# A change to a kernel

A Trainium2 kernel in raw Bass. Each change is traced through the code before it is run; then its result is given, and at the end why.

## The inputs

From the reference program:

~~~python
kernel_name = 'mk_conv_attn_hybrid_d4_conv_nhwc384_r4_16881e'
~~~

The reference program's inputs, by name, type and shape:

~~~text
x: float32 [16, 16, 16, 96]
L0_conv_ln1_w: float32 [96]
L0_conv_ln1_b: float32 [96]
L0_conv_qkv_w: float32 [96, 288]
L0_conv_qkv_b: float32 [288]
L0_conv_proj_w: float32 [96, 96]
L0_conv_proj_b: float32 [96]
L0_conv_rpb_table: float32 [225, 12]
L0_conv_ln2_w: float32 [96]
L0_conv_ln2_b: float32 [96]
L0_conv_mlp_w1: float32 [96, 384]
L0_conv_mlp_b1: float32 [384]
L0_conv_mlp_w2: float32 [384, 96]
L0_conv_mlp_b2: float32 [96]
L1_conv_n1_g: float32 [96]
L1_conv_n1_b: float32 [96]
L1_conv_w_in: float32 [96, 192]
L1_conv_b_in: float32 [192]
L1_conv_k_conv: float32 [3, 3, 1, 192]
L1_conv_on_g: float32 [192]
L1_conv_on_b: float32 [192]
L1_conv_w_out: float32 [192, 96]
L1_conv_b_out: float32 [96]
L1_conv_n2_g: float32 [96]
L1_conv_n2_b: float32 [96]
L1_conv_w1: float32 [96, 384]
L1_conv_b1: float32 [384]
L1_conv_w2: float32 [384, 96]
L1_conv_b2: float32 [96]
L2_attn_Wqkv: float32 [96, 1152]
L2_attn_Wproj: float32 [384, 96]
L2_attn_bproj: float32 [96]
L2_ffn_W1: float32 [384, 96]
L2_ffn_b1: float32 [384]
L2_ffn_W2: float32 [96, 384]
L2_ffn_b2: float32 [96]
L3_attn_Wk: float32 [96, 96]
L3_attn_Wq: float32 [96, 96]
L3_attn_Wv: float32 [96, 96]
L3_attn_Wp: float32 [96, 96]
L3_attn_bp: float32 [96]
L3_ffn_gate_w: float32 [96, 4]
L3_ffn_gate_b: float32 [4]
L3_ffn_w1: float32 [4, 96, 384]
L3_ffn_b1: float32 [4, 384]
L3_ffn_w2: float32 [4, 384, 96]
L3_ffn_b2: float32 [4, 96]
~~~

## The kernel

This version passes the check below. Parts that the changes do not touch are left out, as marked.

~~~python
from contextlib import ExitStack
import numpy as np
import concourse.bass as bass
from concourse import mybir
F32 = mybir.dt.float32
BF16 = mybir.dt.bfloat16
ALU = mybir.AluOpType
ACT = mybir.ActivationFunctionType
AX = mybir.AxisListType
P = 128
IMAGES = 16
SIDE = 16
TOK = SIDE * SIDE
# ... lines 14 to 30 left out
GT = 2 * GIMG
# ... lines 32 to 50 left out
    def sb(self, name, shape, dt=F32, ctx=None):
        return (ctx or self.ctx).enter_context(self.nc.sbuf_tensor(name, shape, dt))
# ... lines 53 to 71 left out
def keep_warm(pe, k, out, times=1):
    n = out.shape[-1] // P
    for _ in range(times):
        pe.matmul(out.rearrange("p (a c) -> p a c", c=P), k.identb[:], k.causal[:, None, :].broadcast_to([P, n, P]),
                  start=True, stop=True, skip_group_check=True)
# ... lines 77 to 80 left out
def normalise(pool, k, s, n, count, y, bias, free, tiles=None):
# ... lines 82 to 91 left out
    after(pool, s["T"], free)
# ... lines 93 to 114 left out
        last = dve.bn_stats(k.stats[:, t, :], k.X[:, bass.ds(n * count + t, 1), :])
    last.then_inc(s["bn"], 1)
    alone(dve, k)
    dve.wait_ge(s["bn"], n + 1)
    for t in range(count):
        last = dve.bn_aggr(k.aggr[:, t, :], k.stats[:, t, :])
    last.then_inc(s["ag"], 1)
    dve.wait_ge(s["ag"], n + 1)
    dve.tensor_copy(tiles_of(k.MV, n * count, count), k.aggr[:, 0:count, :]).then_inc(s["mv"], 1)
def add_and_stats(dve, k, s, n, count, new, replace=False):
    add_new(dve, k, s, n, count, new, replace)
# ... lines 126 to 132 stand in the diff
    s = k.sems("set", "x0 x1 x2 x3 w wr pad ones bv bvwp bp cst bias bn ag mv")
    sb = k.sb
    k.X = sb("X", [P, TILES, C])
    k.MV = sb("MV", [P, TILES, 2])
    k.ident = sb("ident", [P, P])
    k.identb = sb("identb", [P, P], BF16)
    k.causal = sb("causal", [P, P], BF16)
    k.eps = sb("eps", [P, 8, 1])
    k.minus_half = sb("minus_half", [P, 8, 1])
# ... lines 142 to 147 left out
    k.hT = [sb(f"hT{i}", [C, 512]) for i in range(2)]
    loads, table_loads = [], []
    def weight(name, shape, src, dst=None):
        t = sb(name, shape)
        loads.append((t[:] if dst is None else dst(t), src))
        return t
    def column(name, src):
        return weight(name, [src.shape[0], 1], src[:, None])
    def row(name, src):
        return weight(name, [P, src.shape[0]], src[None, :].broadcast_to([P, src.shape[0]]))
    k.g1, k.b1 = column("w_g1", a["L0_conv_ln1_w"]), column("w_b1", a["L0_conv_ln1_b"])
    k.wqkv0 = weight("w_qkv0", [P, 3 * C], a["L0_conv_qkv_w"], lambda t: t[0:C, :])
# ... lines 160 to 163 left out
    k.wp0 = weight("w_p0", [C, C], a["L0_conv_proj_w"])
    bp0 = row("w_bp0", a["L0_conv_proj_b"])
    k.bp0 = sb("bp0", [P, C])
    k.headmask = weight("headmask", [C, H0 // 3], a["headmask"])
# ... lines 168 to 176 left out
    def mlp(p, g, b, w1, b1, w2, b2):
        return dict(g=column(p + "g", g), b=column(p + "b", b), w1=weight(p + "w1", [C, HID], w1),
                    b1=weight(p + "b1", [P, KH], b1.rearrange("(k p) -> p k", p=P)),
                    w2=weight(p + "w2", [P, KH, C], w2.rearrange("(k p) c -> p k c", p=P)), b2=row(p + "b2", b2))
    stage = weight("causal_f", [P, P], a["causal"])
# ... lines 182 to 187 left out
    k.win = weight("w_in", [C, CI], a["L1_conv_w_in"])
    k.bin = weight("b_in", [C, 2], a["L1_conv_b_in"].rearrange("(j p) -> p j", p=C))
# ... lines 190 to 192 left out
    k.ong = weight("on_g", [C, 2], a["L1_conv_on_g"].rearrange("(j p) -> p j", p=C))
    k.onb = weight("on_b", [C, 2], a["L1_conv_on_b"].rearrange("(j p) -> p j", p=C))
    k.wout = weight("w_out", [C, 2, C], a["L1_conv_w_out"].rearrange("(j p) c -> p j c", p=C))
    k.bout = row("b_out", a["L1_conv_b_out"])
    k.perm = weight("perm", [P, P], a["perm"])
    k.mixer = weight("mixer", [P, 2, TOK], a["mixer"].rearrange("(j p) t -> p j t", p=P))
# ... lines 199 to 202 left out
    for part, t in enumerate((k.wq2, k.wk2)):
        for p in range(PAIRS2):
            base = part * H2 * D2 + p * 2 * D2
            loads.append((t[:, p, :, 0:D2], a["L2_attn_Wqkv"][:, base:base + 2 * D2].rearrange("c (h d) -> c h d", h=2)))
    k.wv2 = weight("w_v2", [C, H2 * D2], a["L2_attn_Wqkv"][:, 2 * H2 * D2:3 * H2 * D2])
# ... lines 208 to 212 left out
    k.ones2 = weight("ones2", [P, 1], a["ones2"])
    k.bp2 = row("w_bp2", a["L2_attn_bproj"])
    k.fb1 = weight("f_b1", [P, KH], a["L2_ffn_b1"].rearrange("(k p) -> p k", p=P))
    k.fb2 = row("f_b2", a["L2_ffn_b2"])
    k.wqv3, k.wk3 = sb("w_qv3", [C, H3, 2 * D3]), sb("w_k3", [C, H3, 2 * D3])
    loads.append((k.wqv3[:, :, 0:D3], a["L3_attn_Wq"].rearrange("c (g d) -> c g d", d=D3)))
    loads.append((k.wqv3[:, :, D3:2 * D3], a["L3_attn_Wv"].rearrange("c (g d) -> c g d", d=D3)))
    loads.append((k.wk3[:, :, 0:D3], a["L3_attn_Wk"].rearrange("c (g d) -> c g d", d=D3)))
    k.wp3 = sb("w_p3", [P, H3, C])
# ... lines 222 to 228 stand in the diff
    k.ew1 = weight("e_w1", [C, EXPERTS, HID], a["L3_ffn_w1"].rearrange("e c h -> c e h"))
    k.eb1 = weight("e_b1", [P, EXPERTS, KH], a["L3_ffn_b1"].rearrange("e (k p) -> p e k", p=P))
    k.ew2 = weight("e_w2", [P, EXPERTS, KH, C], a["L3_ffn_w2"].rearrange("e (k p) c -> p e k c", p=P))
    k.eb2 = weight("e_b2", [P, EXPERTS, C], a["L3_ffn_b2"][None, :, :].broadcast_to([P, EXPERTS, C]))
    k.lower = weight("lower", [P, EXPERTS, EXPERTS], a["lower"][None, :, :].broadcast_to([P, EXPERTS, EXPERTS]))
    k.g76, k.g19 = HID // GROUPS, C // GROUPS
    k.less1, k.less2 = sb("f_less1", [k.g76, GROUPS, C]), sb("f_less2", [k.g19, GROUPS, HID])
    k.part = sb("f_part", [P, 2, GROUPS])
    k.mean = sb("f_mean", [P, 2, GROUPS])
    k.f1 = weight("f_w1", [k.g76, GROUPS, C], a["L2_ffn_W1"][0:GROUPS * k.g76, :].rearrange("(g o) c -> o g c", g=GROUPS))
    k.f2 = weight("f_w2", [k.g19, GROUPS, HID], a["L2_ffn_W2"][0:GROUPS * k.g19, :].rearrange("(g o) c -> o g c", g=GROUPS))
# ... lines 240 to 250 left out
    def gpsimd(pool):
# ... lines 252 to 261 left out
        yield
        pool.wait_ge(s["wr"], 16 * len(table_loads))
        pool.tensor_copy(k.bias0[:].rearrange("p h k -> p k h"), bias0r[:, ::-1, :]).then_inc(s["bias"], 1)
        yield
# ... lines 266 to 278 left out
    def vector(dve):
        dve.memset(k.wqkv0[C:P, :], 0.0).then_inc(s["pad"], 1)
        yield
# ... lines 282 to 285 left out
        yield
# ... lines 287 to 290 left out
        last = dve.bn_stats(k.stats[:, t, :], k.X[:, 2 * i + t, None, :])
# ... lines 292 to 294 left out
        last = dve.bn_aggr(k.aggr[:, t, :], k.stats[:, t, :])
# ... lines 296 to 299 left out
def window_attention(k, bank, begin):
    nc = k.nc
    s = k.sems("wa", LN_SEMS + "late init pad bq T hT qk q kx vp v sc add mx sub exp pt pte av rec a oT oTe pj")
    with ExitStack() as ctx:
        def sb(name, shape, dt=F32):
            return k.sb("wa_" + name, shape, dt, ctx)
# ... lines 306 to 316 left out
        rec = sb("rec", [P, H0 // 2, 2, 1])
        A = [sb(f"a{i}", [P, 2, C]) for i in range(2)]
        AT = sb("at", [C, TOK])
        scale = float(D0) ** -0.5
        with nc.Block() as block:
# ... lines 322 to 328 left out
            def _(pool):
                run = begin.gpsimd(pool)
                next(run)
                def norm(n):
                    pool.wait_ge(k.sem["set"]["mv"], n + 1)
                    if n == 0:
                        pool.wait_ge(k.sem["set"]["bp"], 1)
                    normalise(pool, k, s, n, 2, k.Y[n % 2][:, 0:2, :], k.bp0, n - 1, 0 if n == 0 else None)
                norm(0)
                pool.tensor_scalar(bqs[:], k.bq0[:], scale, 0.0, ALU.mult, ALU.add).then_inc(s["bq"], 1)
                norm(1)
                next(run)
                norm(2)
                for u in range(HALVES):
# ... lines 343 to 345 left out
                    if u % 2 == 0 and u // 2 + 3 < IMAGES:
                        norm(u // 2 + 3)
# ... lines 348 to 350 left out
            def _(pe):
                def tokens_t(n):
# ... lines 353 to 357 left out
                    last.then_inc(s["T"], 1)
                def queries_keys(n):
                    pe.wait_ge(s["hT"], n + 1)
# ... lines 361 to 369 left out
                def scores(u):
# ... lines 371 to 381 left out
                    last.then_inc(s["sc"], 1)
                def probs_t(u, b):
                    pe.wait_ge(s["exp"], u + 1)
# ... lines 385 to 390 left out
                def attend(u):
# ... lines 392 to 401 left out
                    last.then_inc(s["av"], 1)
                def outputs_t(n):
                    pe.wait_ge(s["a"], 2 * n + 2)
                    pe.wait_ge(s["hT"], min(n + 5, IMAGES))
# ... lines 406 to 408 left out
                def project(n):
# ... lines 410 to 412 left out
                    last.then_inc(s["pj"], 1)
                begin.tensor(pe)
                keep_warm(pe, k, bank[3][:], 16)
                pe.wait_ge(s["pad"], 1)
                pe.wait_ge(k.sem["set"]["pad"], 1)
# ... lines 418 to 438 left out
            def _(act):
# ... lines 440 to 444 left out
                def exps(u):
                    act.wait_ge(s["sub"], u + 1)
                    act.activation(S[u % 4][:], S[u % 4][:], ACT.Exp).then_inc(s["exp"], 1)
# ... lines 448 to 451 left out
                def tokens(n):
                    act.wait_ge(s["T"], n + 1)
                    after(act, s["vp"], n - 1)
                    act.activation(h2[n % 2][0:C], bank[0][0:C, 0:TOK].rearrange("p (v k) -> p v k", v=4)[:, :, None, :].broadcast_to([C, 4, 2, WTOK]),
                                   ACT.Identity, bias=k.b1[:], scale=k.g1[:]).then_inc(s["hT"], 1)
# ... lines 457 to 470 left out
                act.wait_ge(s["pad"], 1)
# ... lines 472 to 488 left out
            def _(dve):
                def heads_out(u):
                    n, t = u // 2, u % 2
                    dve.wait_ge(s["av"], u + 1)
# ... lines 493 to 495 left out
                    dve.reciprocal(rec[:], o[:, :, 16:18, None]).then_inc(s["rec"], 1)
                    dve.wait_ge(s["rec"], u + 1)
                    dve.tensor_tensor(A[n % 2][:, t, :].rearrange("p (j i d) -> p j i d", j=H0 // 2, i=2),
                                      o[:, :, 0:16].rearrange("p j (i d) -> p j i d", i=2),
                                      rec[:].broadcast_to([P, H0 // 2, 2, D0]), ALU.mult).then_inc(s["a"], 1)
                def residual(n):
                    dve.wait_ge(s["pj"], n + 1)
# ... lines 503 to 510 left out
                def biased_scores(u):
                    x = S[u % 4]
                    dve.wait_ge(s["sc"], u + 1)
# ... lines 514 to 520 left out
                run = begin.vector(dve)
# ... lines 522 to 524 left out
                last.then_inc(s["init"], 1)
                dve.wait_ge(s["init"], 1)
# ... lines 527 to 531 left out
                last.then_inc(s["pad"], 1)
# ... lines 533 to 547 left out
def mlp(k, bank, prefix, w):
    nc = k.nc
    s = k.sems(prefix, LN_SEMS + "T hT up gelu down")
    steps = TILES // 4
    with ExitStack() as ctx:
        G = [k.sb(f"{prefix}_G{i}", [P, KH, 512], F32, ctx) for i in range(2)]
        with nc.Block() as block:
# ... lines 555 to 562 left out
            def _(pe):
# ... lines 564 to 571 left out
                def body(n, slot, first):
# ... lines 573 to 576 left out
                    last.then_inc(s["T"], 1)
                    if not first:
                        down(n - 1, 1 - slot)
                    pe.wait_ge(s["hT"], n + 1)
                    after(pe, s["gelu"], KH * (n - 1))
                    for j in range(KH):
                        pe.matmul(bank[3 * slot + j][:], w["w1"][:, j * P:(j + 1) * P], k.hT[slot][:], start=True, stop=True).then_inc(s["up"], 1)
# ... lines 584 to 594 left out
            def _(dve):
# ... lines 596 to 599 left out
                def body(n, slot, first):
                    dve.wait_ge(s["T"], n + 1)
                    after(dve, s["up"], KH * (n - 1))
                    dve.tensor_scalar(k.hT[slot][:], bank[6][0:C, :], w["g"][:], w["b"][:], ALU.mult, ALU.add).then_inc(s["hT"], 1)
# ... lines 604 to 609 left out
def conv_mixer(k, bank):
    nc = k.nc
    s = k.sems("cm", LN_SEMS + "z T hT in p taps acc1 conv ct loc mix bn2 ag2 va2 rs2 z2 zT zTe out diag init")
    with ExitStack() as ctx:
        def sb(name, shape, dt=F32):
            return k.sb("cm_" + name, shape, dt, ctx)
# ... lines 616 to 624 left out
        with nc.Block() as block:
            @block.gpsimd
            def _(pool):
# ... lines 628 to 631 left out
                last.then_inc(s["init"], 1)
                pool.wait_ge(s["init"], 1)
# ... lines 634 to 642 left out
                def norm(n, slot):
                    normalise(pool, k, s, n, 2, k.Y[slot][:, 0:2, :], k.bout, n - 1)
# ... lines 645 to 654 left out
            def _(pe):
# ... lines 656 to 680 left out
                def tokens(n, slot):
# ... lines 682 to 685 left out
                    last.then_inc(s["T"], 1)
                def widen(n, slot):
                    pe.wait_ge(s["hT"], n + 1)
# ... lines 689 to 702 left out
                def conv_t(n, slot):
# ... lines 704 to 709 left out
                    last.then_inc(s["ct"], 1)
# ... lines 711 to 729 left out
            def _(act):
                act.wait_ge(s["init"], 1)
                def zt(n):
# ... lines 733 to 738 left out
                def tokens(n, slot):
                    act.wait_ge(s["T"], n + 1)
# ... lines 741 to 744 left out
                    last.then_inc(s["hT"], 1)
# ... lines 746 to 756 left out
                def body(n, slot, first, last):
# ... lines 758 to 766 left out
                    act.wait_ge(s["ct"], n + 1)
# ... lines 768 to 818 left out
def centre_weights(pool, k, s):
# ... lines 820 to 823 left out
    for i, (n, w, cols) in enumerate(((k.g76, k.f1, C), (k.g19, k.f2, HID))):
        pool.tensor_scalar(k.mean[:, i, :], k.mean[:, i, :], 1.0 / (n * cols), 0.0, ALU.mult, ALU.add).then_inc(s["mean"], 1)
    pool.wait_ge(s["mean"], 2)
    for i, (n, w, cols) in enumerate(((k.g76, k.f1, C), (k.g19, k.f2, HID))):
        pool.tensor_tensor(w[:], w[:], k.mean[0:n, i, :, None].broadcast_to([n, GROUPS, cols]), ALU.subtract).then_inc(s["centre"], 1)
        pool.wait_ge(s["centre"], i + 1)
def full_attention(k, bank):
    nc = k.nc
    s = k.sems("fa", LN_SEMS + "sum total mean centre less sign init pad T hT pj e sc nm zt aug st exp av otr rec nrm ote out")
    with ExitStack() as ctx:
        def sb(name, shape, dt=F32):
            return k.sb("fa_" + name, shape, dt, ctx)
        A = [sb(f"a{i}", [P, PAIRS2, TOK]) for i in range(2)]
        B = [sb(f"b{i}", [P, PAIRS2, TOK]) for i in range(2)]
        V = [sb(f"v{i}", [P, 2, H2, 64]) for i in range(2)]
        Z = [sb(f"z{i}", [P, 2, P]) for i in range(2)]
        E = [sb(f"e{i}", [P, 2, 2, TOK]) for i in range(2)]
# ... lines 841 to 846 left out
        UNITS = IMAGES * PAIRS2
        blocks1 = T1[:].rearrange("p (b d) -> p b d", d=32)
        blocks2 = T2[:].rearrange("p (b d) -> p b d", d=32)
        with nc.Block() as block:
            @block.gpsimd
            def _(pool):
# ... lines 853 to 855 left out
                last.then_inc(s["init"], 1)
                pool.wait_ge(s["init"], 1)
                for t in V:
                    last = pool.memset(t[:].rearrange("p c h (i d) -> p (c h i) d", i=2)[:, :, HALF:HALF + 1], 1.0)
                last.then_inc(s["init"], 1)
# ... lines 861 to 866 left out
            def _(pe):
                def scores(v):
# ... lines 869 to 877 left out
                    last.then_inc(s["sc"], 1)
                def maxima_t(v):
                    pe.wait_ge(s["nm"], v + 1)
                    for c in range(2):
                        last = pe.transpose(bank[2 * (v % 2) + c][:, 0:P], Z[v % 2][:, c, :], k.ident[:])
                    last.then_inc(s["zt"], 1)
                def shifted(v):
                    n, p, b = v // PAIRS2, v % PAIRS2, 2 * (v % 2)
                    pe.wait_ge(s["aug"], v + 1)
                    for c in range(2):
                        for i in range(2):
                            rows = slice(64 * i, 64 * i + 64)
                            last = pe.matmul(bank[b + i][:, c * TOK:(c + 1) * TOK], B[n % 2][rows, p, c * P:(c + 1) * P],
                                             A[n % 2][rows, p, :], start=True, stop=True)
                    last.then_inc(s["st"], 1)
                def values(v):
                    n, p = v // PAIRS2, v % PAIRS2
                    pe.wait_ge(s["exp"], v + 1)
# ... lines 896 to 902 left out
                    last.then_inc(s["av"], 1)
                def out(n):
                    pe.wait_ge(s["ote"], PAIRS2 * (n + 1))
                    pe.wait_ge(s["hT"], min(n + 3, IMAGES))
# ... lines 907 to 911 left out
                def tokens(m):
# ... lines 913 to 916 left out
                    last.then_inc(s["T"], 1)
                def project(m, j, b):
                    if j == 0:
                        pe.wait_ge(s["hT"], m + 1)
# ... lines 921 to 926 left out
                    last.then_inc(s["pj"], 1)
# ... lines 928 to 966 left out
            def _(act):
                def exps(v):
                    b = 2 * (v % 2)
                    act.wait_ge(s["st"], v + 1)
                    after(act, s["av"], v - 1)
                    act.activation(E[v % 2][:], k.banks[:, b:b + 2, :].rearrange("p i (c q) -> p i c q", c=2), ACT.Exp).then_inc(s["exp"], 1)
                def tokens(m):
                    act.wait_ge(s["T"], m + 1)
                    after(act, s["pj"], 6 * (m - 1))
                    act.activation(k.hT[m % 2][:, 0:TOK], bank[6][0:C, 0:TOK], ACT.Copy).then_inc(s["hT"], 1)
                def project(m, j, b):
                    act.wait_ge(s["pj"], 6 * m + j + 1)
# ... lines 979 to 981 left out
                    if j < 2:
                        act.activation(A[m % 2][:, pair, :], bank[b][:].rearrange("p (a b) -> p a b", a=2), ACT.Copy, scale=scale).then_inc(s["e"], 1)
                    elif j < 4:
                        act.activation(B[m % 2][:, pair, :], bank[b][:].rearrange("p (a b) -> p a b", a=2), ACT.Identity, bias=k.ones2[:]).then_inc(s["e"], 1)
# ... lines 986 to 990 left out
                act.wait_ge(s["init"], 2)
# ... lines 992 to 1013 left out
            def _(dve):
                def maxima(v):
                    b = 2 * (v % 2)
                    dve.wait_ge(s["sc"], v + 1)
                    after(dve, s["zt"], v - 1)
                    dve.tensor_reduce(Z[v % 2][:].rearrange("p c (i d) -> p i c d", i=2)[:, :, :, D2],
                                      k.banks[:, b:b + 2, :].rearrange("p i (c q) -> p i c q", c=2), AX.X, ALU.max, negate=True).then_inc(s["nm"], 1)
                def shift(v):
                    n, p, b = v // PAIRS2, v % PAIRS2, 2 * (v % 2)
                    q = A[n % 2][:, p, :].rearrange("p (c t) -> p c t", c=2)
                    dve.wait_ge(s["zt"], v + 1)
                    dve.tensor_tensor(q, q, k.banks[:, b:b + 2, 0:P], ALU.add).then_inc(s["aug"], 1)
                def pair_out(v):
                    n, p = v // PAIRS2, v % PAIRS2
                    dve.wait_ge(s["av"], v + 1)
                    after(dve, s["nrm"], v)
                    dve.transpose(T1[:], bank[4 + v % 2][:, 0:TOK]).then_inc(s["otr"], 1)
                    dve.wait_ge(s["otr"], v + 1)
                    dve.reciprocal(rc[:], blocks1[:, :, HALF:HALF + 1]).then_inc(s["rec"], 1)
                    dve.wait_ge(s["rec"], v + 1)
                    after(dve, s["ote"], v)
                    dve.tensor_tensor(blocks2[:, :, 0:HALF], blocks1[:, :, 0:HALF],
                                      rc[:].broadcast_to([P, TOK // 32, HALF]), ALU.mult).then_inc(s["nrm"], 1)
                    dve.wait_ge(s["nrm"], v + 1)
                    if p == 0:
                        after(dve, s["out"], n - 1)
                    dve.transpose(OT[n % 2][:, p, :], T2[:]).then_inc(s["ote"], 1)
# ... lines 1041 to 1054 left out
                last.then_inc(s["pad"], 1)
                dve.wait_ge(s["pad"], 1)
# ... lines 1057 to 1074 left out
def binary_ffn(k, bank, ctx, nxt):
    s = k.sem["bf"]
    def sb(name, shape, dt=F32):
        return k.sb("bf_" + name, shape, dt, ctx)
    w1T = sb("w1T", [C, HID])
    w2T = sb("w2T", [P, KH, C])
    hT = sb("hT", [C, GT * P])
# ... lines 1082 to 1094 left out
    def gpsimd(pool):
        run = nxt.gpsimd(pool)
# ... lines 1097 to 1104 left out
    def tensor(pe):
        def up(g):
            pe.wait_ge(s["hT"], g + 1)
            for j in range(KH):
                for i in range(2):
                    u = 2 * j + i
                    after(pe, s["h"], 6 * g + u - 3)
                    pe.matmul(bank[2 + u % 4][:, 0:half], w1T[:, j * P:(j + 1) * P], hT[:, i * half:(i + 1) * half], start=True, stop=True).then_inc(s["up"], 1)
# ... lines 1113 to 1121 left out
        def tokens(g):
# ... lines 1123 to 1126 left out
            last.then_inc(s["T"], 1)
# ... lines 1128 to 1136 left out
        run = nxt.tensor(pe)
        for g in range(GROUPS + 1):
# ... lines 1139 to 1150 left out
            if g == GROUPS:
                next(run)
# ... lines 1153 to 1155 left out
            if g == GROUPS - 1:
                next(run)
        for _ in run:
            pass
    def scalar(act):
        def tokens(g):
            act.wait_ge(s["T"], g + 1)
            after(act, s["up"], 6 * g)
            for i in range(2):
                last = act.activation(hT[:, i * half:(i + 1) * half], bank[i][0:C, 0:half], ACT.Copy)
            last.then_inc(s["hT"], 1)
        tokens(0)
        run = nxt.scalar(act)
        for g in range(GROUPS):
# ... lines 1170 to 1177 left out
            else:
                next(run)
# ... lines 1180 to 1182 left out
        for _ in run:
            pass
    def vector(dve):
        run = nxt.vector(dve)
        next(run)
# ... lines 1188 to 1223 left out
        for g in range(GROUPS + 1):
# ... lines 1225 to 1230 left out
            else:
                next(run)
            if g >= 1:
                quantised_output(g - 1)
        for _ in run:
            pass
    return Stage(gpsimd, tensor, scalar, vector)
def causal_attention(k, bank, ctx, nxt):
    s = k.sem["ca"]
    prev = k.sem["bf"]
    NJ = 4
    NG = IMAGES // NJ
    UN = 2 * H3
    UNITS = NG * UN
    R = TOK * H3
    def sb(name, shape, dt=F32):
        return k.sb("ca_" + name, shape, dt, ctx)
    A = [sb(f"a{i}", [P, R]) for i in range(2)]
    B = [sb(f"b{i}", [P, R]) for i in range(2)]
    V = [sb(f"v{i}", [P, 2 * H3, NJ, 2 * D3]) for i in range(2)]
    Z = [sb(f"z{i}", [P, 2, P]) for i in range(2)]
    E = [sb(f"e{i}", [P, NJ, 3 * P]) for i in range(2)]
    T1 = sb("t1", [P, TOK])
    T2 = sb("t2", [P, TOK])
# ... lines 1255 to 1261 stand in the diff
        return slice(32 * j, 32 * j + n)
# ... lines 1263 to 1268 stand in the diff
        last.then_inc(s["init"], 1)
        pool.wait_ge(s["init"], 1)
# ... lines 1271 to 1282 stand in the diff
        def scores(u, p, c):
            n, h = u // UN, u % UN // 2
            for jj in range(2):
                j = 2 * p + jj
                pe.matmul(bank[j][:, c * P:(2 * c + 1) * P], A[n % 2][strip(j, D3), cols(h, c, c + 1)],
                          B[n % 2][strip(j, D3), cols(h, 0, c + 1)], start=(c == 0), stop=False, skip_group_check=True)
        def shifted(u, p, c):
# ... lines 1290 to 1297 stand in the diff
                                 mask[:, None, :].broadcast_to([P, 2, P]), start=False, stop=True, skip_group_check=True)
            return last
        def products(u):
            p = u % 2
            new, old = u < UNITS, 1 <= u <= UNITS
            if new:
                if u % UN == 0:
                    pe.wait_ge(s["abe"], 6 * (u // UN + 1))
                after(pe, s["exp"], u - 1)
                if u // UN == NG - 1 or u % UN in (4, 5, 6):
                    keep_warm(pe, k, bank[2 * p][:])
            if old:
                pe.wait_ge(s["aug"], u)
            for c in range(2):
# ... lines 1312 to 1324 stand in the diff
                last = pe.transpose(bank[2 * (u % 2) + c][:, 3 * P:4 * P], Z[u % 2][:, c, :], k.ident[:])
# ... lines 1326 to 1332 stand in the diff
            elif h == 1:
                after(pe, s["oc"], NJ * (n - 1) + 1)
            for c in range(2):
                for j in range(NJ):
                    last = pe.matmul(bank[4][strip(j), c * P:TOK], V[n % 2][:, 2 * h + c, j, :], E[step % 2][:, j, 2 * c * P:(c + 2) * P],
                                     start=(c == 0), stop=(c == 1), skip_group_check=True)
            last.then_inc(s["av"], 1)
        def tokens(m, i):
            if i == 0:
                pe.wait_ge(s["y"], m + 1)
                after(pe, s["abe"], 6 * m)
                after(pe, s["v"], 3 * m)
            elif m == 1:
# ... lines 1346 to 1348 left out
            last.then_inc(s["T"], 1)
        def project(m, q, b, i):
            if q == 0 and i == 0:
                pe.wait_ge(s["hT"], 2 * m + 2)
            g = 2 * (q % 3) + i
            w = k.wqv3 if q < 3 else k.wk3
            for j in range(NJ):
                last = pe.matmul(bank[b][strip(j), i * TOK:(i + 1) * TOK], w[:, g, :], k.hT[j // 2][:, j % 2 * TOK:(j % 2 + 1) * TOK],
                                 start=True, stop=True)
            if i == 1:
                last.then_inc(s["ab"], 1)
        def value_rows(m, q, b):
            for i in range(4):
                last = pe.transpose(bank[b][:, i * P:(i + 1) * P], A[m % 2][:, (4 * q + i) * P:(4 * q + i + 1) * P], k.ident[:])
            last.then_inc(s["vt"], 1)
        def out(n, i):
            if i == 0:
                if n == NG - 1:
                    pe.wait_ge(k.sem["ex"]["gate"], 1)
                pe.wait_ge(s["ote"], H3 * (n + 1))
                pe.wait_ge(s["otr"], min(H3 * (n + 1) + 1, UNITS // 2))
            for g in range(3 * i, 3 * i + 3):
                for j in range(NJ):
                    last = pe.matmul(bank[4 + j][0:C, 0:TOK], k.wp3[strip(j), g, :],
                                     OT[n % 2][strip(j)].rearrange("p (t g) -> p g t", g=H3)[:, g, :], start=(g == 0), stop=(g == H3 - 1))
            if i == 1:
                last.then_inc(s["pj"], 1)
        def out_t(n, half):
            pe.wait_ge(s["oc"], NJ * (n + 1))
# ... lines 1378 to 1380 left out
            last.then_inc(s["bt"], 1)
        def work(u, i):
            n, slot = u // UN, u % UN
            m, fetch, write = n + 1, n + 1 < NG, n >= 1
            if slot == 0 and fetch:
                tokens(m, i)
            elif slot == 1 and fetch:
# ... lines 1388 to 1390 left out
            elif slot == 2 and fetch:
                project(m, 1, 5, i)
            elif slot == 3 and fetch:
                project(m, 2, 6, i)
            elif slot == 4 and fetch:
                if i == 0:
                    pe.wait_ge(s["abe"], 6 * m + 1)
                project(m, 3, 7, i)
            elif slot == 5 and write:
                if fetch and i == 0:
                    pe.wait_ge(s["abe"], 6 * m + 4)
                out(n - 1, i)
            elif slot == 6 and fetch:
                if i == 0:
                    pe.wait_ge(s["abe"], 6 * m + 2)
                    after(pe, s["oc"], NJ * (n - 1) + 2)
                project(m, 4, 5, i)
            elif slot == 7 and write:
                out_t(n - 1, i)
            elif slot == 8 and fetch:
                if i == 0:
                    pe.wait_ge(s["abe"], 6 * m + 5)
                project(m, 5, 5, i)
            elif slot in (9, 10) and not fetch and i == 0 and u < UNITS:
                next(run)
            elif slot == 9 and fetch and i == 0:
                pe.wait_ge(s["abe"], 6 * m + 3)
                after(pe, s["x"], 2 * n - 1)
                value_rows(m, 0, 6)
            elif slot == 10 and fetch and i == 0:
                pe.wait_ge(s["abe"], 6 * m + 6)
                value_rows(m, 1, 5)
            elif slot == 11 and fetch and i == 0:
                pe.wait_ge(s["abe"], 6 * m + 4)
                after(pe, s["x"], 2 * n)
                value_rows(m, 2, 7)
        run = nxt.tensor(pe)
# ... lines 1428 to 1432 left out
        pe.wait_ge(s["abe"], 3)
        for q in range(3):
            value_rows(0, q, (2, 3, 4)[q])
        yield
        work(0, 0)
        products(0)
        yield
        work(0, 1)
        for u in range(1, UNITS + 1):
# ... lines 1442 to 1452 left out
        values(UNITS // 2 - 1)
        next(run)
# ... lines 1455 to 1461 left out
    def scalar(act):
        def exps(u):
            act.wait_ge(s["st"], u + 1)
            after(act, s["av"], u // 2 - 1)
            p = u % 2
            act.activation(E[u // 2 % 2][:, 2 * p:2 * p + 2, :], k.banks[:, 2 * p:2 * p + 2, 0:3 * P], ACT.Exp).then_inc(s["exp"], 1)
        def tokens(m, i):
            act.wait_ge(s["T"], 2 * m + i + 1)
            after(act, s["ab"], 6 * m)
            act.activation(k.hT[i][:], bank[(5 if m else 0) + i][0:C, :], ACT.Copy).then_inc(s["hT"], 1)
        def project(m, q, b):
            act.wait_ge(s["ab"], 6 * m + q + 1)
# ... lines 1474 to 1478 left out
            if q < 3:
                act.activation(dst, src, ACT.Copy, scale=k.rows3[:, 0:1]).then_inc(s["abe"], 1)
            else:
                act.activation(dst, src, ACT.Identity, bias=k.rows3[:, 1:2]).then_inc(s["abe"], 1)
        def value_rows(m, q, b):
            act.wait_ge(s["vt"], 3 * m + q + 1)
# ... lines 1485 to 1488 left out
        def out(n):
            act.wait_ge(s["pj"], n + 1)
            after(act, s["bt"], 2 * n)
            for j in range(NJ):
                act.activation(OC[:, j, :], bank[4 + j][0:C, 0:TOK], ACT.Copy).then_inc(s["oc"], 1)
# ... lines 1494 to 1507 left out
        run = nxt.scalar(act)
# ... lines 1509 to 1512 left out
        yield
        for q in range(3, 6):
            project(0, q, (5, 0, 1)[q - 3])
        act.wait_ge(s["init"], 2)
        for q in range(3):
            value_rows(0, q, (2, 3, 4)[q])
        for u in range(UNITS + 2):
# ... lines 1520 to 1522 left out
            if u in (UNITS - 3, UNITS - 1):
                next(run)
        next(run)
        out(NG - 1)
        for _ in run:
            pass
    def vector(dve):
        def maxima(u):
            p = u % 2
            dve.wait_ge(s["sc"], u + 1)
            after(dve, s["zt"], u - 1)
# ... lines 1534 to 1536 left out
            last.then_inc(s["nm"], 1)
        def shift(u):
            n, h, p = u // UN, u % UN // 2, u % 2
            half = slice(64 * p, 64 * p + 64)
            q = A[n % 2][half, h * TOK:(h + 1) * TOK].rearrange("p (c t) -> p c t", c=2)
            dve.wait_ge(s["zt"], u + 1)
            dve.scalar_tensor_tensor(out=q, in0=q, scalar=k.rows3[half, 2:3], in1=k.banks[half, 2 * p:2 * p + 2, 3 * P:4 * P],
                                     op0=ALU.mult, op1=ALU.add).then_inc(s["aug"], 1)
        def heads_out(step):
            n, h = step // H3, step % H3
            dve.wait_ge(s["av"], step + 1)
            after(dve, s["nrm"], step)
            dve.transpose(T1[:], bank[4][:, 0:TOK]).then_inc(s["otr"], 1)
            dve.wait_ge(s["otr"], step + 1)
            dve.reciprocal(rc[:], blocks1[:, :, 0:1]).then_inc(s["rec"], 1)
            dve.wait_ge(s["rec"], step + 1)
            after(dve, s["ote"], step)
            dve.tensor_tensor(blocks2[:, :, D3:2 * D3], blocks1[:, :, D3:2 * D3],
                              rc[:].broadcast_to([P, TOK // 32, D3]), ALU.mult).then_inc(s["nrm"], 1)
            dve.wait_ge(s["nrm"], step + 1)
            if h == 0:
                after(dve, s["pj"], n - 1)
            dve.transpose(OT[n % 2][:, h * TOK:(h + 1) * TOK], T2[:]).then_inc(s["ote"], 1)
        def residual(n, half):
            dve.wait_ge(s["bt"], 2 * n + half + 1)
# ... lines 1562 to 1565 left out
        last.then_inc(s["pad"], 1)
        dve.wait_ge(s["pad"], 1)
        yield
        run = nxt.vector(dve)
        for u in range(1, UNITS + 3):
            n, slot = u // UN, u % UN
            if u <= UNITS:
                maxima(u - 1)
            if u == 1:
                yield
            if slot in (8, 9) and n >= 1:
                statistics(dve, k, s, 2 * (n - 1) + slot - 8, 4)
            if u <= UNITS:
                shift(u - 1)
            if u in (UNITS - 2, UNITS):
                next(run)
# ... lines 1582 to 1586 left out
        for half in range(2):
            residual(NG - 1, half)
        for half in range(2):
            statistics(dve, k, s, 2 * (NG - 1) + half, 4)
        for _ in run:
            pass
    return Stage(gpsimd, tensor, scalar, vector)
def experts(k, bank, ctx, out):
# ... lines 1595 to 1601 left out
    def sb(name, shape, dt=F32):
        return k.sb("ex_" + name, shape, dt, ctx)
# ... lines 1604 to 1612 left out
    def gpsimd(pool):
# ... lines 1614 to 1624 left out
                pool.wait_ge(s["g4"], n + 1)
                after(pool, s["g3"], u)
                pool.tensor_tensor(tmp[0][:], tmp[0][:], tmp[1][:], ALU.add).then_inc(s["g5"], 1)
            x = k.X[:].rearrange("p (s t) c -> p s t c", t=4)[:, bass.ds(n, 1), :, :]
            alone(pool, k)
            pool.wait_ge(s["g5"], (EXPERTS - 1) * (n + 1))
            pool.tensor_tensor(x, x, tmp[0][:, None, :, :], ALU.add).then_inc(s["xb"], 1)
        def norm(n, slot):
            pool.wait_ge(prev["mv"], n + 1)
            if n < 2:
                pool.wait_ge(prev["T"], 6 + 2 * n)
            normalise(pool, k, s, n, 4, k.Y[slot][:, 0:4, :], None, n - 1, 4 * n)
        norm(0, 0)
        for n, slot, first, last in order:
            if not last:
                norm(n + 1, 1 - slot)
            bias(n, slot)
        yield
    def tensor(pe):
        def tokens(n, slot):
            pe.wait_ge(s["y"], n + 1)
            after(pe, s["hT"], n)
            if n < 2:
                pe.wait_ge(prev["x"], 6 + 2 * n)
            for t in range(4):
                last = pe.transpose(bank[6][0:C, t * P:(t + 1) * P], k.Y[slot][:, t, :], k.ident[:])
            last.then_inc(s["T"], 1)
        def gate(n, slot):
            pe.wait_ge(s["hT"], n + 1)
            after(pe, s["gate"], GATE * (n - 1) + 1)
            for t in range(4):
                last = pe.matmul(bank[7][:, t * EXPERTS:(t + 1) * EXPERTS], k.hT[slot][:, t * P:(t + 1) * P], k.gw[:], start=True, stop=True)
            last.then_inc(s["gl"], 1)
        def up(n, e, slot):
            for j in range(KH):
                v = KH * e + j
                after(pe, s["gelu"], UP * n + v + 1 - NB)
                pe.matmul(bank[v % NB][:], k.ew1[:, e, j * P:(j + 1) * P], k.hT[slot][:], start=True, stop=True).then_inc(s["up"], 1)
# ... lines 1663 to 1672 left out
        yield
        gate(0, 0)
        yield
        pe.wait_ge(prev["exp"], 2 * H3 * IMAGES // 4)
        up(0, 0, 0)
        yield
        up(0, 1, 0)
        yield
        for n, slot, first, last in order:
            for e in range(EXPERTS):
# ... lines 1683 to 1686 left out
                elif not first:
# ... lines 1688 to 1693 left out
    def scalar(act):
        def tokens(n, slot):
            act.wait_ge(s["T"], n + 1)
            after(act, s["up"], UP * (n - 1))
            after(act, s["gl"], n - 1)
            act.activation(k.hT[slot][:], bank[6][0:C, :], ACT.Copy).then_inc(s["hT"], 1)
        def exps(n, slot):
            act.wait_ge(s["gate"], GATE * n + 3)
            act.activation(L[slot][:], L[slot][:], ACT.Exp).then_inc(s["exp"], 1)
# ... lines 1703 to 1709 left out
        yield
        exps(0, 0)
        yield
        gelus(0, 0)
        yield
        for n, slot, first, last in order:
# ... lines 1716 to 1722 left out
    def vector(dve):
# ... lines 1724 to 1733 left out
        def top2(n, slot):
            w = L[slot]
            dve.wait_ge(s["exp"], n + 1)
# ... lines 1737 to 1743 left out
            dve.tensor_tensor(ge[:], other, own, ALU.is_ge).then_inc(s["gate"], 1)
# ... lines 1745 to 1775 left out
        yield
        top2(0, 0)
        yield
        for n, slot, first, last in order:
# ... lines 1780 to 1791 left out
    def sync(sp):
        dst = out.rearrange("b (y i) c d -> (i c) (b y) d", y=2)
        for n in range(steps):
            sp.wait_ge(s["acc"], 4 * EXPERTS * (n + 1))
            sp.dma_start(dst[:, 4 * n:4 * n + 4, :], k.X[:, 4 * n:4 * n + 4, :]).then_inc(s["st"], 16)
        sp.wait_ge(s["st"], 16 * steps)
    return Stage(gpsimd, tensor, scalar, vector, sync)
def build(nc, a, out):
    with ExitStack() as ctx:
        k = Core(nc, ctx)
        k.banks = ctx.enter_context(nc.psum_tensor("bank", [P, 8, 512], F32))
        bank = [k.banks[:, i, :] for i in range(8)]
# ... lines 1804 to 1806 left out
        for i, (phase, more, norm) in enumerate(phases):
# ... lines 1808 to 1810 left out
        with ExitStack() as own:
            for name, sems in (("bf", BF_SEMS), ("ca", CA_SEMS), ("ex", EX_SEMS)):
# ... lines 1813 to 1835 left out
def constants():
    f = np.float32
    decay, gain = 0.6, 0.4
    d = np.abs(np.arange(SIDE)[:, None] - np.arange(SIDE)[None, :])
    scan = gain * decay ** d * (1 + (d == 0))
    eye = np.eye(SIDE)
    mixer = np.eye(TOK) + 0.25 * (np.kron(eye, scan) + np.kron(scan, eye))
    tok = np.arange(TOK).reshape(2, WS, 2, WS).transpose(0, 2, 1, 3).reshape(-1)
    return {
        "ident": np.eye(P, dtype=f),
        "mixer": mixer.astype(f),
        "perm": (tok[0:P, None] == np.arange(P)[None, :]).astype(f),
# ... lines 1848 to 1854 stand in the diff
    }
def kernel(**inputs):
    import concourse.bacc as bacc
    from concourse.bass_utils import run_bass_kernel_spmd
    nc = bacc.Bacc("TRN2", target_bir_lowering=False, num_devices=1)
    arrays = {name: np.ascontiguousarray(value) for name, value in inputs.items()}
    arrays.update(constants())
    a = {name: nc.dram_tensor(f"in_{name}", v.shape, mybir.dt.from_np(v.dtype), kind="ExternalInput").ap()
         for name, v in arrays.items()}
    out = nc.dram_tensor("out_tokens", (IMAGES, SIDE, SIDE, C), F32, kind="ExternalOutput").ap()
# ... lines 1865 to 1867 left out
~~~

## The check

Each version is built for the chip and then run in the instruction-level simulator with its race detector on. The run must end, and the outputs must be finite and agree with the reference within bounds. A version can fail by a data race, a semaphore race, a deadlock, NaN or inf, wrong values, a read of memory that it has not written, or a refusal by the build. The simulator fills memory that was never written with NaN and refuses most reads of bytes that still belong to an earlier tile. The race detector takes semaphore waits and drains, with what follows from them, as order. Queue order serves between TensorE's matmuls and transposes, except in the row-tile case below; on another engine it does not order a compute instruction's write after an earlier compute instruction's read, whatever the distance. It also counts as data races, when nothing orders them, two engines on one PSUM bank and 32-partition quadrant, reads included; two matmuls from different row tiles of one tiling mode into one bank and quadrant; and two Pool instructions in which different Q7 cores both read or both write the same 16 partitions, the cores being counted from each operand's start partition. A wait on an engine's compute instruction covers its earlier compute instructions. Most reads of SBUF or PSUM bytes last written under another tensor's name are refused, padding included.

## Change 1, to the kernel above

~~~diff
--- before.py
+++ after.py
@@ -126,7 +126,7 @@
     statistics(dve, k, s, n, count)
 LN_SEMS = "var centred rstd y xb x bn ag mv "
 BF_SEMS = LN_SEMS + "tw twe T hT up h am bc1 ar1 c1 clip gelu down z am2 bc2 ar2 c2 zc top0 inv0 top1 inv1"
-CA_SEMS = LN_SEMS + "init cmask pad T hT ab abe vt v sc nm zt aug st exp av otr rec nrm ote pj oc bt"
+CA_SEMS = LN_SEMS + "init cmask pad T hT ab abe vt v sc nm zt aug st exp sel av otr rec nrm ote pj oc bt"
 EX_SEMS = LN_SEMS + "T hT gl gate exp up gelu down acc g3 g4 g5 st"
 def setup(k, bank, a):
     nc = k.nc
@@ -222,7 +222,6 @@
     for j in range(4):
         loads.append((k.wp3[32 * j + D3:32 * j + 2 * D3, :, :], a["L3_attn_Wp"].rearrange("(g d) c -> d g c", d=D3)))
     k.rows3 = weight("rows3", [P, 3], a["rows3"])
-    k.causalt = weight("causal_t", [P, P], a["causalt"])
     k.bp3 = row("w_bp3", a["L3_attn_bp"])
     k.gw = weight("w_gate", [C, EXPERTS], a["L3_ffn_gate_w"])
     k.gb = row("b_gate", a["L3_ffn_gate_b"])
@@ -1255,7 +1254,6 @@
     rc = sb("rc", [P, TOK // 32, 1])
     OT = [sb(f"ot{i}", [P, R]) for i in range(2)]
     OC = sb("oc", [C, NJ, TOK])
-    causalT = sb("ct", [P, P], BF16)
     blocks1 = T1[:].rearrange("p (b d) -> p b d", d=32)
     blocks2 = T2[:].rearrange("p (b d) -> p b d", d=32)
     def strip(j, n=2 * D3):
@@ -1263,6 +1261,13 @@
     def cols(h, lo, hi):
         return slice(h * TOK + lo * P, h * TOK + hi * P)
     def gpsimd(pool):
+        def chosen(u):
+            p = u % 2
+            pool.wait_ge(s["exp"], u + 1)
+            for a in range(2):
+                e = E[u // 2 % 2][:, 2 * p:2 * p + 2, 2 * a * P:(2 * a + 1) * P]
+                last = pool.affine_select(e, e, [[0, 2], [1, P]], ALU.is_ge, 0.0, base=0, channel_multiplier=-1)
+            last.then_inc(s["sel"], 1)
         run = nxt.gpsimd(pool)
         for t in V:
             last = pool.memset(t[:], 0.0)
@@ -1271,12 +1276,17 @@
         for t in V:
             last = pool.memset(t[:, :, :, 0:1], 1.0)
         last.then_inc(s["init"], 1)
-        pool.tensor_copy(causalT[:], k.causalt[:]).then_inc(s["cmask"], 1)
         yield
         pool.wait_ge(prev["T"], GROUPS)
-        for m in range(NG):
+        def norm(m):
             pool.wait_ge(prev["mv"], min(-(-8 * (m + 1) // GT), GROUPS))
             normalise(pool, k, s, m, 2 * NJ, k.Y[m % 2][:], k.bp3, 2 * (m - 1), 2 * NJ * m)
+        norm(0)
+        norm(1)
+        for u in range(UNITS):
+            chosen(u)
+            if u % UN == 6 and u // UN + 2 < NG:
+                norm(u // UN + 2)
         for _ in run:
             pass
     def tensor(pe):
@@ -1290,8 +1300,9 @@
             n, h = u // UN, u % UN // 2
             for jj in range(2):
                 j = 2 * p + jj
-                pe.matmul(bank[j][:, 2 * c * P:(c + 2) * P], B[n % 2][strip(j), cols(h, c, c + 1)],
-                          A[n % 2][strip(j), cols(h, c, 2)], start=(c == 0), stop=False, skip_group_check=True)
+                last = pe.matmul(bank[j][:, 2 * c * P:(c + 2) * P], B[n % 2][strip(j), cols(h, c, c + 1)],
+                                 A[n % 2][strip(j), cols(h, c, 2)], start=(c == 0), stop=(c == 1), skip_group_check=True)
+            return last
         def masked(p, mask):
             for jj in range(2):
                 last = pe.matmul(bank[2 * p + jj][:].rearrange("p (a c) -> p a c", a=2)[:, :, 0:P], k.identb[:],
@@ -1312,13 +1323,11 @@
                 if new:
                     scores(u, p, c)
                 if old:
-                    shifted(u - 1, 1 - p, c)
+                    last = shifted(u - 1, 1 - p, c)
+            if old:
+                last.then_inc(s["st"], 1)
             if new:
                 masked(p, k.causal).then_inc(s["sc"], 1)
-            if old:
-                if u == 1:
-                    pe.wait_ge(s["cmask"], 1)
-                masked(1 - p, causalT).then_inc(s["st"], 1)
         def maxima_t(u):
             pe.wait_ge(s["nm"], u + 1)
             for c in range(2):
@@ -1326,7 +1335,7 @@
             last.then_inc(s["zt"], 1)
         def values(step):
             n, h = step // H3, step % H3
-            pe.wait_ge(s["exp"], 2 * step + 2)
+            pe.wait_ge(s["sel"], 2 * step + 2)
             after(pe, s["otr"], step)
             if h == 0:
                 pe.wait_ge(s["v"], 3 * (n + 1))
@@ -1848,7 +1857,6 @@
         "headmask": (np.arange(C)[:, None] // D0 % (H0 // 3) == np.arange(H0 // 3)[None, :]).astype(f),
         "causal": np.where(np.arange(P)[:, None] >= np.arange(P)[None, :], 0.0, -1e30).astype(f),
         "ones2": (np.arange(P)[:, None] % 64 == D2).astype(f),
-        "causalt": np.where(np.arange(P)[:, None] <= np.arange(P)[None, :], 0.0, -1e30).astype(f),
         "rows3": np.tile(np.stack([np.where(np.arange(2 * D3) < D3, float(C) ** -0.5, 1.0), np.arange(2 * D3) == D3,
                                    np.arange(2 * D3) < D3], 1), (4, 1)).astype(f),
         "lower": (np.arange(EXPERTS)[None, :] < np.arange(EXPERTS)[:, None]).astype(f),
~~~

### Trace

1. The diff, hunk by hunk.
 - CA_SEMS gains `sel`, and `cmask` stays listed.
 - setup drops the load `causal_t`; `constants()` later drops `causalt`.
 - causal_attention drops the BF16 buffer `causalT`.
 - gpsimd gains `chosen(u)`: two `affine_select` calls in place on E[u//2%2], then `sel`.
 - The gpsimd body drops the `causalT` copy. Its norms become norm(0), norm(1), then a loop of 48 `chosen`, with norm(m) at `u % UN == 6`.
 - `shifted` gets `stop=(c == 1)` and returns its last matmul.
 - `products` moves the `st` increment onto that matmul and drops the second mask.
 - `values` waits on `sel` instead of `exp`.

2. Constants. Slots run to 11 in `work`, and `abe` counts by 6, so H3 = 6 and UN = 12. IMAGES = 16 and NJ = 4 give NG = 4 and UNITS = 48. The expert stage's wait `2 * H3 * IMAGES // 4` is also 48, which agrees.

3. Removed names. `causalT` was read only in `masked(1 - p, causalT)`, with its wait on `cmask`. Both go together, so no wait is left on a semaphore that nobody raises. `k.causalt` was read only by the removed copy. `masked(p, k.causal)` remains for the row maxima.

4. Is the mask the same? `shifted` puts keys on partitions and queries on columns. c=0 writes columns 0:256 (queries 0..255), and c=1 writes 256:384 (queries 128..255 against keys 128..255). The diagonal blocks are 0:128 and 256:384. `chosen` takes `2 * a * P:(2 * a + 1) * P`, giving 0:128 and 256:384. The affine value is column minus partition, kept where it is >= 0, so query >= key. The removed `causalt` had 0 where row <= column. The two masks agree, and the pattern [[0,2],[1,128]] matches the view [128,2,128].

5. Could the unmasked exponentials matter? Future keys now reach Exp without -1e30, shifted by a maximum taken over allowed keys only. A difference would have to pass about 88 to overflow. With scores scaled by C^-0.5 that looks unlikely, and the select replaces the value rather than multiplying it. The printed code does not bound it, so a small doubt stays.

6. PSUM flags for `shifted`: c=0 has start=True in bank j and clears the bank's bits; c=1 has start=False at 256:384, where bits are clear, so it overwrites. The Trainium skill's PSUM page states that a matmul without first_mm overwrites where the bit is clear. `scores(u)` interleaves in the other pair of banks. Bank j is always written from row strip j, so no two row tiles share it here. The `st` increment sits on the c=1, jj=1 matmul, the last of that unit, and covers the earlier ones.

7. E's hazards. ACT writes E for u and raises `exp`; Pool waits `exp >= u+1`, rewrites its blocks and raises `sel`. `values(step)` waits `sel >= 2*step+2`, covering both halves. At u=4, `exps` reuses slot 0 after `av >= 1`, which means values(0), which waited on sel 2. So Pool's writes come before the reuse. Both selects start at partition 0, so each Q7 core stays on its own partitions. E is SBUF, so Pool may touch it. Data order holds.

8. Norms inside the loop. norm(2) comes after chosen(6), norm(3) after chosen(18). tokens(2) is called at slot 0 of n=1, u=12, and waits y >= 3. chosen(6) needs exp 7, hence st 7, hence products(7), all before u=12. norm(2) waits T >= 2, raised by tokens(0). For norm(3): T >= 4 comes from tokens(1), called at u=0, and tokens(3) is called at u=24, after chosen(18). No cycle in the first, a middle or the last norm.

9. What else was on Pool after the norms? `for _ in run: pass` drives `nxt.gpsimd`, the expert stage, whose first work is `norm(0, 0)`. It formerly stood right after the four norms; it now stands after chosen(47). Pool is one in-order stream, and chosen(47) holds it until `exp >= 48`. Does anything need the expert norm before that?

10. PE's `work` has `elif slot in (9, 10) and not fetch and i == 0 and u < UNITS: next(run)`. For n=3, fetch is false, so this happens at u=45 and u=46. The expert tensor generator runs lines left out up to its first `yield`, then `gate(0, 0)`, then yields again, then waits `prev["exp"]` for 48. So gate(0,0) is issued at u=46 at the latest.

11. Follow gate(0,0). It does `pe.wait_ge(s["hT"], 1)` on the expert `hT`. That is raised by ACT's expert `tokens`, which waits expert `T >= 1`. That `T` comes from PE's expert `tokens`, which does `pe.wait_ge(s["y"], 1)`. The printed source of the expert normalised tile is Pool's `norm(0, 0)`, through `normalise(pool, k, s, ...)`. The increment itself lies in left-out lines, but `k.Y[slot]` for this stage is produced there.

12. Values at the stall. PE is at u=46 (or at u=45, if its expert tokens sit in the left-out lines there). Products are issued only up to about 46. `st` for unit 46 is raised inside products(47), and for unit 47 inside products(48), so `st` stays at 46 or less. ACT's exps(46) waits `st >= 47` and never runs. Pool's chosen(46) waits `exp >= 47` and never passes, so norm(0,0) is never issued, expert `y` stays 0, and PE never leaves u=45 or 46. The cycle is PE → Pool → ACT → PE.

13. Could another route break it? Pool's generator `run` is created at the top but is advanced only in the final loop, so no expert Pool work precedes `chosen`. The left-out lines 1442 to 1452 hold the order of `work` and `products` within one u; either order leaves products(48) behind work(46, 0). Before the change Pool could run norm(0,0) as soon as the attention `mv` reached 1, in mid-attention, which is what these early calls rely on.

14. Weighing. The mask, the E hazards and the PSUM flags hold; overflow is a remote possibility. The stall near u=45 or 46 follows on every schedule, since it depends only on queue order and counts. The forecast is a hang: PE waits for the expert norm, which Pool holds behind selects that need PE's later units.

Verdict before the run: it deadlocks (chance of passing: 4 in 100).

### Result

The version deadlocked.

~~~text
DeadlockException: Deadlock detected!
simulate(): machine quiescent with 15 timeline(s) still parked — deadlock:
  Core 0: PE waits for PL, PL waits for ACT, ACT waits for PE.
  The program has branches, so an instruction said to be still to come may never run.
  Core 0: PE is stuck at I-10756 (EventSemaphore, just before kernel.py:1659): ex_y (Sem202) is 0 and must be >= 1. PL I-8909 (TensorTensor, kernel.py:100) w
~~~

## Trying a fix

Steps 9 to 13 found it: PE's stuck `ex_y` (0, must be >= 1) is the expert `y`. The cut line names PL I-8909. A repair must issue `norm(0, 0)` before the last selects; yielding before `bias` allows that and keeps them.

~~~diff
--- before.py
+++ after.py
@@ -1288,4 +1288,6 @@
             if u % UN == 6 and u // UN + 2 < NG:
                 norm(u // UN + 2)
+            if u == 2 * UN + 6:
+                next(run)
         for _ in run:
             pass
@@ -1645,4 +1647,5 @@
             normalise(pool, k, s, n, 4, k.Y[slot][:, 0:4, :], None, n - 1, 4 * n)
         norm(0, 0)
+        yield
         for n, slot, first, last in order:
             if not last:
~~~

Pool now issues the expert `norm(0, 0)` after `chosen(30)`. Its waits, `T` >= 6 and `mv` >= 1, come from units 12 and about 20, so no later select is needed, and PE asks for `y` only near unit 45. The norms keep their order, so the reuse of `k.Y` is unchanged. Left-out lines and unmasked exponentials that might overflow remain a small risk; a pass is likely. Chance of passing: 87 in 100.

The patched version passed the check.

The pass confirms that issuing the expert `norm(0, 0)` after `chosen(30)` removes the cycle; the patched version was not run on a chip. It cures the fault and keeps all the selects; the expert `norm(1, 1)` and `bias(0, 0)` still stand behind `chosen(47)`, as in change 1. "A repair must issue" is too strong: later `next(run)` calls on the other engines could also serve. No run tested either hunk alone.

## Why change 1 failed

A wait at the head of an in-order queue holds back everything behind it, even work that does not depend on it. The rule comes from the code's waits together with the Trainium skill's TensorE page, on which GPSIMD is strict FIFO per Q7 core. Before the change, the four attention norms came directly ahead of the expert norm, with no select between. A chip would hang too (not run).

The trace in hindsight. Steps 9 to 13 decided it.

Step 6 is false in "Bank j is always written from row strip j": `masked` with `k.identb[:]` and the transposes with `k.ident[:]` write those banks from all 128 rows.

Steps 10 and 11 rested partly on left-out lines for where the expert `tokens` is called and where `y` is raised. The message shows PE at the expert `tokens` waiting for `ex_y`, and the pass of the patch bears out that `norm(0, 0)` raises it. Step 5's overflow doubt is settled for the check's data, because the patched version keeps the same select and passed.

To carry over. When work with waits is added to an in-order engine ahead of other work, find every point at which another engine waits for that other work, and check that it does not stand behind a wait that only what follows that point can satisfy.
